# A change to a kernel

A Trainium2 kernel in raw Bass. Each change is traced through the code before it is run; then its result is given, and at the end why.

## The inputs

From the reference program:

~~~python
kernel_name = 'mk_macaron_d2_jaxref_r8_925d19'
~~~

The reference program's inputs, by name, type and shape:

~~~text
L0_attn_X: float32 [2, 1024, 128]
L0_attn_W_KQV: float32 [384, 128]
L0_attn_W_O: float32 [128, 128]
L0_ffn_weight_q: int8 [128, 128]
L0_ffn_weight_scale: float32 [128]
L0_ffn_bias: float32 [128]
L1_attn_w_q: float32 [16, 64, 128]
L1_attn_w_k: float32 [16, 64, 128]
L1_attn_w_v: float32 [16, 64, 128]
L1_attn_w_o: float32 [1024, 128]
L1_ffn_w_gate: int32 [384, 128]
L1_ffn_w_up: int32 [384, 128]
L1_ffn_w_down: int32 [128, 384]
~~~

## The kernel

This version passes the check below. Parts that the changes do not touch are left out, as marked.

~~~python
from contextlib import ExitStack
import concourse.bass as bass
from concourse import mybir
ALU = mybir.AluOpType
ACT = mybir.ActivationFunctionType
AX = mybir.AxisListType
F32 = mybir.dt.float32
BF16 = mybir.dt.bfloat16
F16 = mybir.dt.float16
I32 = mybir.dt.int32
I64 = mybir.dt.int64
P = 128
B = 2
S = 1024
T = S // P
H = 16
D0 = P // H
D1 = 64
HID = 384
HC = HID // P
SLOTS = 8
GH = 4
G = B * H // GH
GB = H // GH
SHIFT_TOP, SHIFT_LOW = 2.0**14, 2.0**3
QK_BOUND = 4096.0
NP = H // 2
LN_EPS = 1e-5
Q_EPS = 1e-6
MAGIC = 1.5 * 2.0**23
SCALE0 = float(D0) ** -0.5
SCALE1 = float(D1) ** -0.5
W_SCALE = 1.0 / 127.0
RING = 3
Q_PARTS = (0, 0, 1, 1, 0, 2)
K_PARTS = (0, 1, 0, 1, 2, 0)
SHIFT_SLOT = 6
def plan_units():
    units = []
    def int_ffn(s):
        for b in range(B):
            units.append((("turn", s, b), "A"))
            units.append((("mm", s, b), "V"))
    def gated_ffn(s):
        for b in range(B):
            units.append((("turn", s, b), "A"))
            for c in range(HC):
                units.append((("up", s, b, c), "AV"))
            units.append((("mm", s, b), "V"))
# ... lines 50 to 65 left out
UNITS = plan_units()
UNIT_AT = {key: n for n, (key, _) in enumerate(UNITS)}
def filled(key):
    return UNIT_AT[key] + 1
def read_by(engine, n):
    return sum(engine in who for _, who in UNITS[: n + 1])
def grouped(widths, heads):
    steps = []
    for t, w in widths:
        n = min(heads, 1 if w > 512 else 2 if w > 256 else 4)
        steps += [(t, j, n) for j in range(0, heads, n)]
    return steps
MAX_WIDTHS = [(t, (t + 1) * P) for t in range(T)]
EXP_WIDTHS = [(t, (T - t) * P) for t in range(T)]
MAX_STEPS, EXP_STEPS = grouped(MAX_WIDTHS, GH), grouped(EXP_WIDTHS, GH)
PAIR_MAXES, PAIR_EXPS = grouped(MAX_WIDTHS, 2), grouped(EXP_WIDTHS, 2)
KT_AT = (4, 10)
AHEAD = 2
def group_steps(exps, maxes, turn_after):
    steps = []
    due = list(MAX_STEPS) if maxes else []
# ... lines 87 to 101 left out
PROJ_AT = {3: "proj_q", 5: "proj_k", 12: "proj_v"}
MAX_FROM, MAX_EACH = 6,2
def pair_steps(exps, maxes, project):
    steps = []
    due = [("max", 1, m, "V") for m in PAIR_MAXES] if maxes else []
# ... lines 107 to 123 left out
    def __init__(self, steps, times=1, after=None):
        self.steps, self.times = steps, times
        self.before = after
        self.n0 = after.n0 + after.times * len(after.steps) if after else 0
        self.c0 = {e: (after.c0[e] + after.times * after.reads(e)) if after else 0 for e in "AV"}
        assert times == 1 or len(steps) % RING == 0
    def reads(self, e, upto=None):
        return sum(s[-1] == e for s in self.steps[:upto])
    def filled(self, k, i):
        return self.n0 + k + 1 + i * len(self.steps)
    def read(self, e, k, i):
        return self.c0[e] + self.reads(e, k + 1) + i * self.reads(e)
    def bank(self, k):
        return 2 * ((self.n0 + k) % RING)
# ... lines 138 to 150 left out
SETS = 3
GROUP_FIRST = Turn(
# ... lines 153 to 156 left out
GROUP_LOOP = Turn(SETS * group_steps(True, True, True), (G - 2) // SETS, GROUP_FIRST)
GROUP_LAST = Turn(group_steps(True, True, False) + group_steps(True, False, False), 1, GROUP_LOOP)
PAIR_FIRST = Turn(
# ... lines 160 to 162 left out
def pair_turns():
    turns, after = [], PAIR_FIRST
    for b in range(B):
        loop = Turn(SETS * pair_steps(True, True, True), (NP - 2) // SETS, after)
        ends = b == B - 1
        last = Turn(pair_steps(True, True, not ends) + pair_steps(True, not ends, not ends)
                    + [("wo", 0, None, "V")], 1, loop)
        turns.append((loop, last))
        after = last
    return turns
PAIR_TURNS = pair_turns()
def macaron_block_kernel(nc, x, w_kqv, w_o0, w_int, w_scale, bias, w_q, w_k, w_v, w_o1, w_gate, w_up,
                         w_down, ident, mask_q, mask_k, head_mask, rope_cos, rope_sin, out):
    ctx = ExitStack()
    with ctx:
        def sb(name, shape, dt=F32):
            return ctx.enter_context(nc.sbuf_tensor(name, shape, dt))
        def sem(name):
            return ctx.enter_context(nc.semaphore(name))
        X = sb("X", [P, B, T, P])
        work = sb("work", [P, 2, B, T, P])
        D = work[:, 0]
        W = work[:, 1]
        XQ = sb("XQ", [P, B, T, P], BF16)
        XQT = sb("XQT", [P, B, S], BF16)
        XT = sb("XT", [P, B, S])
        ffn_h = sb("ffn_h", [P, HC, S])
        big = sb("big", [P, 16384])
        Pr = sb("Pr", [P, 2, GH, S])
# ... lines 192 to 194 left out
        OT = sb("OT", [P, S])
# ... lines 196 to 210 left out
        bias_s = sb("bias_s", [P, P])
# ... lines 212 to 228 left out
        KT = [kt_01[:, 0], kt_01[:, 1], kt_2]
        QT = ffn_h[:, 0].bitcast(BF16).rearrange("p (n s) -> p n s", n=2)
# ... lines 231 to 233 left out
        VS = [vs_01[:, 0], vs_01[:, 1], XQ[:, :, :, :].rearrange("p b t c -> p (b t c)").bitcast(F32).rearrange(
# ... lines 235 to 239 left out
        YT = big[:, 8192:16384].rearrange("p (n s) -> p n s", n=NP)
# ... lines 241 to 244 left out
        V1 = [ffn_h[:, r].rearrange("p (t c) -> p t c", t=T) for r in range(SETS)]
# ... lines 246 to 252 left out
        R = prf[:, 4096:5120].rearrange("p (t c) -> p t c", t=4)
# ... lines 254 to 258 left out
        ps = ctx.enter_context(nc.psum_tensor("ps", [P, 8, 512], F32))
        def banks(b, n):
            return ps[:, b:b + n, :].rearrange("p a c -> p (a c)")
        def ubank(key):
            return 4 * (UNIT_AT[key] % 2)
# ... lines 264 to 267 left out
        norm_ready = sem("norm_ready")
        pe_unit, act_unit, dve_unit = sem("pe_unit"), sem("act_unit"), sem("dve_unit")
        split_done, dups_done, slots_set = sem("split_done"), sem("dups_done"), sem("slots_set")
        ring_filled, ring_act, ring_dve = sem("ring_filled"), sem("ring_act"), sem("ring_dve")
        ring_read = {"A": ring_act, "V": ring_dve}
        shift_ready, acts_laid = sem("shift_ready"), sem("acts_laid")
        v_staged, vs_set = sem("v_staged"), sem("vs_set")
        pv0, acc0_saved = sem("pv0"), sem("acc0_saved")
        pv1, acc1_saved = sem("pv1"), sem("acc1_saved")
        rows_set, w_staged = sem("rows_set"), sem("w_staged")
        bias_added = sem("bias_added")
        wmax_ready, scale_ready, w_scaled = sem("wmax_ready"), sem("scale_ready"), sem("w_scaled")
        high_done, low_done, copy_done = sem("high_done"), sem("low_done"), sem("copy_done")
        shift1_ready = sem("shift1_ready")
        summed = sem("summed")
        y_done = sem("y_done")
        dve_step = sem("dve_step")
# ... lines 285 to 290 left out
        def _(sp):
            for b in range(B):
                sp.dma_start(X[:, b], x_v[:, b]).then_inc(x_in[b], 16)
            sp.dma_start(wkqv_s[:], w_kqv).then_inc(w_in, 16)
            sp.dma_start(cosT, rope_cos).then_inc(w_in, 16)
            sp.dma_start(sinT, rope_sin).then_inc(w_in, 16)
            sp.dma_start(raw_gu[:, 0, :], w_gate).then_inc(w_in, 16)
            sp.dma_start(raw_gu[:, 1, :], w_up).then_inc(w_in, 16)
            sp.dma_start(raw_d, w_down.rearrange("(n p) c -> p n c", p=P)).then_inc(w_in, 16)
            sp.dma_start(wo0_s[:], w_o0).then_inc(w_in, 16)
            for n, w in enumerate((w_q, w_k, w_v)):
                sp.dma_start(wqkv1[:, n, :], w).then_inc(w_in, 16)
            sp.dma_start(wo1_s[:], w_o1.rearrange("(n p) c -> p n c", p=P)).then_inc(w_in, 16)
            for b in range(B):
                sp.wait_ge(dve_unit, read_by("V", UNIT_AT[("mm", 5, b)]))
                sp.dma_start(o_v[:, b], X[:, b]).then_inc(out_done, 16)
            sp.wait_ge(out_done, 16 * B)
        K_LOADS, W_LOADS = 7, 11
        FREE = 2
        START = 1
        @block.gpsimd
        def _(pool):
            g = nc.gpsimd
            def add_bias(s):
                for b in range(B):
                    pool.wait_ge(norm_ready, B * s + b + 1)
                    g.tensor_tensor(X[:, b], X[:, b], bias_s[:].unsqueeze(1).to_broadcast([P, T, P]),
                                    ALU.add).then_inc(bias_added, 1)
            g.memset(Qs[:, :, :, 6:8, :].rearrange("p n t s c -> p (n t) (s c)"), 0.0)
            g.memset(Ks[:, :, :, 6:8, :].rearrange("p n t s c -> p (n t) (s c)"), 0.0).then_inc(slots_set, 1)
            g.memset(vs_01[:], 0.0).then_inc(vs_set, 1)
            pool.wait_ge(slots_set, 1)
            g.memset(Ks[:, :, :, SHIFT_SLOT, :].rearrange("p n t (h d) -> p (n t) h d", h=2)[:, :, :, 0:3],
                     1.0).then_inc(slots_set, 1)
            add_bias(0)
            pool.wait_ge(pe_unit, filled(("turn", 0, B - 1)))
            g.memset(VS[2], 0.0).then_inc(vs_set, 1)
            pool.wait_ge(vs_set, 2)
            for r in range(SETS):
                g.memset(VS[r][:, :, :, D0:D0 + 1].rearrange("p t h c -> p (t h) c"), 1.0).then_inc(vs_set, 1)
            pool.wait_ge(vs_set, 2 + SETS)
            pool.wait_ge(act_unit, read_by("A", UNIT_AT[("qkv", B - 1, 1)]))
            for group in range(G):
                if group >= SETS:
                    pool.wait_ge(pv0, T * (group - SETS + 1) + FREE)
                g.tensor_copy(VS[group % SETS][:, :, :, 0:D0],
                              V0[:, group].rearrange("p t (h d) -> p t h d", h=GH)).then_inc(v_staged, 1)
            pool.wait_ge(ring_filled, GROUP_LAST.filled(len(GROUP_LAST.steps) - 1, 0))
            add_bias(2)
            pool.wait_ge(bias_added, 2 * B)
            for r in range(SETS):
                if r == SETS - 1:
                    pool.wait_ge(pe_unit, filled(("turn", 4, B - 1)))
                g.memset(Q2[r][D1:P], 0.0)
                g.memset(K2[r][D1:P], 0.0).then_inc(rows_set, 1)
                pool.wait_ge(rows_set, 3 * r + 1)
                g.memset(K2[r][D1:D1 + 2], SHIFT_LOW).then_inc(rows_set, 1)
                pool.wait_ge(rows_set, 3 * r + 2)
                g.memset(K2[r][D1:D1 + 1], SHIFT_TOP).then_inc(rows_set, 1)
                pool.wait_ge(rows_set, 3 * r + 3)
            def stage_weights(n, r):
                g.tensor_copy(ws1[:, r], wqkv1[:, 0:2, bass.ds(n * P, P)]).then_inc(w_staged, 1)
            def low_parts(first, start):
                r, pair = first % SETS, first + start
                for n, (low, high) in enumerate(((Q2[r][0:D1], Q1[r]), (K1[r][D1:P], K1[r]))):
                    pool.wait_ge(high_done, 2 * pair + n + 1)
                    for head in range(2):
                        rows = slice(head * D1, (head + 1) * D1)
                        if n or head or first:
                            pool.wait_ge(low_done, 4 * pair + 2 * n + head)
                        if n and head:
                            pool.wait_ge(copy_done, 2 * pair + 2)
                        g.tensor_tensor(low[:, head], qk_raw[rows, n], high[rows, head],
                                        ALU.subtract).then_inc(low_done, 1)
            def pair_turn(turn, i, first, start):
                done = 0
                for k, (kind, h, arg, reader) in enumerate(turn.steps):
                    pair = first + start + done
                    if kind == "exp":
                        t, j, n = arg
                        if (t, j) == (0, 0) and first + done + 2 < B * NP:
                            pool.wait_ge(low_done, 4 * (pair + 2))
                            stage_weights((first + done + 2) % NP + start, (first + done + 2) % SETS)
                            pool.wait_ge(w_staged, pair + 3)
                        elif (t, j) == (0, 0):
                            pool.wait_ge(low_done, 4 * B * NP)
                        if t and j + n == 2:
                            pool.wait_ge(ring_act, turn.read("A", k, i))
                            pool.wait_ge(summed, (T - 1) * pair + t - 1 + START)
                            total = Psum[(first + done) % SETS][:, :, t * P:]
                            g.tensor_tensor(total, total, Pr1[(t - 1) % 3][:, :, 0:(T - t) * P], ALU.add).then_inc(summed, 1)
                    if turn is PAIR_FIRST and kind == "proj_v":
                        low_parts(first + h, 0)
                    if kind == "sums" and first + done + 2 < B * NP:
                        pool.wait_ge(summed, (T - 1) * (pair + 1) + START)
                        low_parts(first + done + 2, start)
                    if kind == "sums":
                        done += 1
            pool.wait_ge(w_scaled, 1)
            pool.wait_ge(rows_set, 3 * SETS)
            stage_weights(0, 0)
            stage_weights(1, 1)
            pool.wait_ge(w_staged, 2)
            pair_turn(PAIR_FIRST, 0, -1, 0)
            for b, (loop, last) in enumerate(PAIR_TURNS):
# ... lines 396 to 399 left out
        def _(act):
            a = nc.scalar
            for dst, src in ((id_s[:], ident), (raw_int, w_int), (wsc_s[:], w_scale), (bias_s[:], bias),
                             (raw_masks[:, 0], mask_q), (raw_masks[:, 1], mask_k), (hm_s[:], head_mask)):
                act.dma_start(dst, src).then_inc(k_in, 16)
            def unit(key):
                act.wait_ge(pe_unit, filled(key))
            def ln_square(s, b):
                act.wait_ge(centred, B * s + b + 1)
                a.activation(W[:, b], D[:, b], ACT.Square).then_inc(squared, 1)
            def ln_root(s, b):
                act.wait_ge(var_ready, B * s + b + 1)
                a.activation(stats[:, 3, b, :], stats[:, 2, b, :], ACT.Sqrt).then_inc(sd_ready, 1)
            def turned(s, b, dst, bf=False):
                key = ("turn", s, b)
                unit(key)
                src = banks(ubank(key), 1).bitcast(BF16) if bf else banks(ubank(key), 2)
                a.activation(dst, src, ACT.Copy).then_inc(act_unit, 1)
            def norm(s):
                for b in range(B):
                    ln_square(s, b)
                for b in range(B):
                    ln_root(s, b)
            def gated(s):
                norm(s)
                for b in range(B):
                    turned(s, b, XT[:, b])
                    for c in range(HC):
                        key = ("up", s, b, c)
                        unit(key)
                        last = ("up", s, b, c - 2) if c >= 2 else ("up", s, b - 1, c + 1) if b else None
                        if last:
                            act.wait_ge(dve_unit, read_by("V", UNIT_AT[last]))
                        a.activation(ffn_g[:, c % 2 if b == 0 else (c + 1) % 2], banks(ubank(key), 2),
                                     ACT.Silu).then_inc(act_unit, 1)
# ... lines 435 to 440 left out
            def copy_values(b, half):
                key = ("qkv", b, half)
                unit(key)
                src = ps[:, ubank(key):ubank(key) + 4, 2 * P:3 * P]
                a.activation(V0[:, b * GB:(b + 1) * GB, 4 * half:4 * half + 4, :].rearrange("p g t c -> p t g c"),
                             src.rearrange("p t (g c) -> p t g c", g=GB), ACT.Copy).then_inc(act_unit, 1)
            def copy_parts(b, half):
                act.wait_ge(split_done, 2 * b + half + 1)
                for stack, parts in ((Qs, Q_PARTS), (Ks, K_PARTS)):
                    for slot, part in enumerate(parts):
                        if slot != parts.index(part):
                            view = stack[:, b * NP:(b + 1) * NP, 4 * half:4 * half + 4]
                            ins = a.activation(view[:, :, :, slot, :], view[:, :, :, parts.index(part), :],
                                               ACT.Copy)
                ins.then_inc(dups_done, 1)
# ... lines 456 to 461 left out
            def group_turn(turn, i, g0):
                base, par = g0
                done = 0
                for k, (kind, ahead, arg, reader) in enumerate(turn.steps):
                    if kind == "heads":
                        done += 1
                        continue
                    if reader != "A":
                        continue
                    slot = banks(turn.bank(k), 2)
                    r = (par + done + ahead) % SETS
                    if kind == "k":
                        act.wait_ge(ring_filled, turn.filled(k, i))
                        for hh in range(2):
                            ins = a.activation(KT[r][:, 2 * arg + hh], slot.bitcast(BF16)[:, 0:S], ACT.Copy,
                                               scale=hm_s[:, hh:hh + 1])
                        ins.then_inc(ring_act, 1)
                    if kind == "exp":
                        t, j, n = arg
                        w = (T - t) * P
                        if j == 0:
                            act.wait_ge(pv0, T * (base + done) + t + 1)
                        act.wait_ge(ring_filled, turn.filled(k, i))
                        src = slot.rearrange("p (n c) -> p n c", n=n)[:, :, 0:w]
                        a.activation(Pr[:, t % 2, j:j + n, 0:w], src, ACT.Exp, scale=SCALE0).then_inc(ring_act, 1)
                        if t == T - 1:
                            act.wait_ge(pv0, T * (base + done + 1) + FREE)
                            a.activation(OT[:], banks(6, 2), ACT.Copy).then_inc(acc0_saved, 1)
# ... lines 490 to 512 left out
            def pair_turn(turn, i, first, start):
                done = 0
                for k, (kind, h, arg, reader) in enumerate(turn.steps):
                    slot = banks(turn.bank(k), 2)
                    if kind in ("proj_q", "proj_k"):
                        n, pair = int(kind == "proj_k"), first + start + done + h
                        if first + done + h > 0:
                            act.wait_ge(low_done, 4 * pair - 2 + 2 * n)
                        act.wait_ge(ring_filled, turn.filled(k, i))
                        a.activation(qk_raw[:, n], slot, ACT.Copy).then_inc(ring_act, 1)
                    if kind == "proj_v":
                        act.wait_ge(ring_filled, turn.filled(k, i))
                        a.activation(V1[(first + done + h) % SETS], slot.rearrange("p (t c) -> p t c", t=T),
                                     ACT.Copy).then_inc(ring_act, 1)
                    if kind == "shift":
                        act.wait_ge(ring_filled, turn.filled(k, i))
                        a.activation(Q2[(first + done + 1) % SETS][D1:D1 + 2, h],
                                     slot.bitcast(F16)[D1:D1 + 2, 0:S], ACT.Copy).then_inc(ring_act, 1)
                    if kind == "exp":
                        t, j, n = arg
                        w, pair = (T - t) * P, first + start + done
                        if j == 0 and (t == 1 or t > 3):
                            behind = max(t - 3, 0)
                            act.wait_ge(pv1, T * pair + behind + (t > 1) + START)
                            act.wait_ge(summed, (T - 1) * pair + behind + START)
                        act.wait_ge(ring_filled, turn.filled(k, i))
                        dst = Pr1[(t - 1) % 3] if t else Psum[(first + done) % SETS]
                        a.activation(dst[:, j:j + n, 0:w], slot.rearrange("p (n c) -> p n c", n=n)[:, :, 0:w],
                                     ACT.Exp, scale=exp_scale[:, 0:1]).then_inc(ring_act, 1)
                        if t == T - 1:
                            act.wait_ge(pv1, T * (pair + 1) + START)
                            act.wait_ge(y_done, pair + START)
                            a.activation(y_raw[:], banks(6, 2), ACT.Copy).then_inc(acc1_saved, 1)
                    if kind == "sums":
                        act.wait_ge(ring_filled, turn.filled(k, i))
                        a.activation(sums_s, slot, ACT.Copy).then_inc(ring_act, 1)
                        done += 1
# ... lines 550 to 556 left out
        def _(dve):
            v = nc.vector
            steps = [0, None, 0]
            def link(ins):
                ins.then_inc(dve_step, 1)
                steps[0] += 1
                dve.wait_ge(dve_step, steps[0] if steps[1] is None else steps[0] + steps[1] * steps[2])
            def small(ap):
                return ap.unsqueeze(2).to_broadcast([P, T, P])
# ... lines 566 to 569 left out
            def centre(s, b):
                if s == 0:
                    dve.wait_ge(x_in[b], 16)
                link(v.reduce_sum(stats[:, 0, b, :], X[:, b], AX.X))
                link(v.tensor_scalar(stats[:, 1, b, :], stats[:, 0, b, :], 1.0 / P, None, ALU.mult))
                v.tensor_tensor(D[:, b], X[:, b], small(stats[:, 1, b, :]), ALU.subtract).then_inc(centred, 1)
            def variance(s, b):
                dve.wait_ge(squared, B * s + b + 1)
                link(v.reduce_sum(stats[:, 0, b, :], W[:, b], AX.X))
                v.tensor_scalar(stats[:, 2, b, :], stats[:, 0, b, :], 1.0 / P, LN_EPS, ALU.mult,
                                ALU.add).then_inc(var_ready, 1)
            def normalise(s, b):
                dve.wait_ge(sd_ready, B * s + b + 1)
                r, t, var = stats[:, 4, b, :], stats[:, 5, b, :], stats[:, 2, b, :]
                link(v.reciprocal(r, stats[:, 3, b, :]))
                link(v.tensor_tensor(t, r, r, ALU.mult))
                link(v.tensor_tensor(t, t, var, ALU.mult))
                link(v.tensor_scalar(t, t, -0.5, 1.5, ALU.mult, ALU.add))
                link(v.tensor_tensor(r, r, t, ALU.mult))
                return v.tensor_tensor(D[:, b], D[:, b], small(r), ALU.mult)
            def norm(s, to_turn=True):
                for b in range(B):
                    centre(s, b)
                for b in range(B):
                    variance(s, b)
                for b in range(B):
                    ins = normalise(s, b)
                    if to_turn:
                        ins.then_inc(norm_ready, 1)
                    else:
                        link(ins)
            def prepare():
                dve.wait_ge(k_in, 16 * K_LOADS)
                v.tensor_copy(idb_s[:], id_s[:])
                v.tensor_copy(idh_s[:], id_s[:])
                v.tensor_copy(mq_s[:], raw_masks[:, 0])
                v.tensor_copy(mk_s[:], raw_masks[:, 1])
                v.tensor_copy(wint_s[:], raw_int.bitcast(I32).rearrange("p (c two) -> p c two", two=2)[:, :, 0]).then_inc(wprep, 1)
                v.tensor_scalar(wsc_s[:], wsc_s[:], 0.5, None, ALU.mult)
                link(v.tensor_scalar(bias_s[:], bias_s[:], 0.5, None, ALU.mult))
            def int_ffn(s):
# ... lines 611 to 613 left out
                for b in range(B):
# ... lines 615 to 619 left out
                    link(v.tensor_scalar(W[:, b], W[:, b], MAGIC, MAGIC, ALU.add, ALU.subtract))
                    v.tensor_scalar(XQ[:, b], W[:, b], 127.0, -128.0, ALU.min, ALU.max).then_inc(norm_ready, 1)
                for b in range(B):
                    key = ("mm", s, b)
                    dve.wait_ge(pe_unit, filled(key))
                    acc = banks(ubank(key), 2).rearrange("p (t c) -> p t c", t=T)
                    for t in range(T):
                        ins = v.scalar_tensor_tensor(W[:, b, t], acc[:, t], stats[:, 7, b, t:t + 1], wsc_s[:],
                                                     ALU.mult, ALU.mult)
                    ins.then_inc(dve_unit, 1)
                    dve.wait_ge(dve_unit, read_by("V", UNIT_AT[key]))
                    dve.wait_ge(bias_added, B * (s // 2) + b + 1)
                    link(v.tensor_tensor(X[:, b], X[:, b], W[:, b], ALU.add))
            def add_to_x(key, b, factor):
                dve.wait_ge(pe_unit, filled(key))
                acc = banks(ubank(key), 2).rearrange("p (t c) -> p t c", t=T)
                v.scalar_tensor_tensor(X[:, b], acc, factor, X[:, b], ALU.mult, ALU.add).then_inc(dve_unit, 1)
                dve.wait_ge(dve_unit, read_by("V", UNIT_AT[key]))
            def gated(s):
                norm(s)
                for b in range(B):
                    for c in range(HC):
                        key = ("up", s, b, c)
                        dve.wait_ge(act_unit, read_by("A", UNIT_AT[key]))
                        dve.wait_ge(pe_unit, filled(key))
                        v.tensor_tensor(ffn_h[:, c], ffn_g[:, c % 2 if b == 0 else (c + 1) % 2],
                                        banks(ubank(key) + 2, 2), ALU.mult).then_inc(dve_unit, 1)
                    add_to_x(("mm", s, b), b, 0.5)
# ... lines 648 to 681 left out
            v.tensor_reduce(wmax[:, 1:2], wqkv1[:, 1], AX.X, ALU.max,
                            apply_absolute_value=True).then_inc(wmax_ready, 1)
            def group_turn(turn, i, base, next_group, par=0):
                done = 0
                for k, (kind, ahead, arg, reader) in enumerate(turn.steps):
                    if reader != "V":
                        continue
                    dve.wait_ge(ring_filled, turn.filled(k, i))
                    slot = banks(turn.bank(k), 2)
                    if kind == "max":
                        t, j, n = arg
                        src = slot.rearrange("p (n c) -> p n c", n=n)[:, :, 0:(t + 1) * P]
                        v.tensor_reduce(mx0[:, t, j:j + n], src, AX.X, ALU.max, negate=True).then_inc(ring_dve, 1)
                        if (t, j + n) == (T - 1, GH):
                            dve.wait_ge(ring_dve, turn.read("V", k, i))
                            view = Qs[:, bass.ds(2 * (next_group + done), 2), :, SHIFT_SLOT, :]
                            view = view.rearrange("p a t (h d) -> p a t h d", h=2)
                            by_pair = [m.rearrange("p t (a h) -> p a t h", a=2) for m in (mx0[:], mr0[:, 0], mr0[:, 1])]
                            link(v.tensor_copy(view[:, :, :, :, 0], by_pair[0]))
                            link(v.tensor_tensor(by_pair[1], by_pair[0], view[:, :, :, :, 0], ALU.subtract))
                            link(v.tensor_copy(view[:, :, :, :, 1], by_pair[1]))
                            link(v.tensor_tensor(by_pair[2], by_pair[1], view[:, :, :, :, 1], ALU.subtract))
                            v.tensor_copy(view[:, :, :, :, 2], by_pair[2]).then_inc(shift_ready, 1)
                    if kind in ("q", "shifted_q"):
                        dst = QT if kind == "q" else QmT[(par + done + ahead) % SETS]
                        v.tensor_copy(dst, slot.bitcast(BF16).rearrange("p (n s) -> p n s", n=2)).then_inc(ring_dve, 1)
                    if kind == "heads":
                        src = slot.rearrange("p (t h c) -> p t h c", t=T, h=GH)
                        link(v.reciprocal(rs0[:], src[:, :, :, D0]))
                        v.tensor_tensor(acts[:, base + done].rearrange("p t (h d) -> p t h d", h=GH),
                                        src[:, :, :, 0:D0], rs0[:].unsqueeze(3).to_broadcast([P, T, GH, D0]),
                                        ALU.mult).then_inc(ring_dve, 1)
                        done += 1
            def looped(times, links, body):
                start = steps[0]
                with dve.Fori(0, times) as i:
                    steps[1:] = [i, links]
                    body(i)
                assert steps[0] == start + links, (steps[0] - start, links)
                steps[:] = [start + links * times, None, 0]
# ... lines 722 to 726 left out
            dve.wait_ge(pe_unit, filled(("wscale",)))
            v.tensor_scalar(wsum[:], ps[:, ubank(("wscale",)), 0:2], 1e-15, None, ALU.max).then_inc(dve_unit, 1)
            dve.wait_ge(dve_unit, read_by("V", UNIT_AT[("wscale",)]))
            link(v.reciprocal(wsum[:], wsum[:]))
# ... lines 731 to 740 left out
            def pair_turn(turn, i, first, start):
                done = 0
                for k, (kind, h, arg, reader) in enumerate(turn.steps):
                    slot = banks(turn.bank(k), 2)
                    if kind in ("proj_q", "proj_k"):
                        n = 2 * (first + start + done + h) + (2 if kind == "proj_k" else 1)
                        r = (first + done + h) % SETS
                        dve.wait_ge(ring_act, turn.read("A", k, i))
                        stack, raw = (Q1[r], qk_raw[:, 0]) if kind == "proj_q" else (K1[r], qk_raw[:, 1])
                        v.tensor_copy(stack[0:D1, 0], raw[0:D1])
                        v.tensor_copy(stack[D1:P, 1], raw[D1:P]).then_inc(high_done, 1)
                        dve.wait_ge(high_done, n)
                        if kind == "proj_q":
                            v.tensor_copy(stack[D1:P, 0], stack[0:D1, 0])
                        else:
                            v.tensor_copy(K2[r][0:D1, 0], stack[0:D1, 0])
                            v.tensor_copy(K2[r][0:D1, 1], stack[D1:P, 1])
                        v.tensor_copy(stack[0:D1, 1], stack[D1:P, 1]).then_inc(copy_done, 1)
                    if kind == "max":
                        t, j, n = arg
                        dve.wait_ge(ring_filled, turn.filled(k, i))
                        src = slot.rearrange("p (n c) -> p n c", n=n)[:, :, 0:(t + 1) * P]
                        v.tensor_reduce(mx1[:, j:j + n, t], src, AX.X, ALU.max, negate=True).then_inc(ring_dve, 1)
                        if (t, j + n) == (T - 1, 2):
                            dve.wait_ge(ring_dve, turn.read("V", k, i))
                            link(v.tensor_scalar(mx1[:], mx1[:], 1 / SHIFT_TOP, None, ALU.mult))
                            link(v.tensor_copy(sh1[:, :, :, 0], mx1[:]))
                            link(v.tensor_tensor(mx1[:], mx1[:], sh1[:, :, :, 0], ALU.subtract))
                            v.tensor_scalar(sh1[:, :, :, 1], mx1[:], SHIFT_TOP / SHIFT_LOW, None,
                                            ALU.mult).then_inc(shift1_ready, 1)
                    if kind == "sums":
                        dve.wait_ge(ring_act, turn.read("A", k, i))
                        link(v.reciprocal(rec_s, sums_s))
                        v.tensor_tensor(YT[:, bass.ds((first + done) % NP + start, 1)].rearrange("p n s -> p (n s)"),
                                        y_raw[:], rec_s, ALU.mult).then_inc(y_done, 1)
                        done += 1
                    if kind == "wo":
                        dve.wait_ge(ring_filled, turn.filled(k, i))
                        half = X[:, first // NP]
                        v.tensor_tensor(half, slot.rearrange("p (t c) -> p t c", t=T), half,
                                        ALU.add).then_inc(ring_dve, 1)
            pair_turn(PAIR_FIRST, 0, -1, 0)
            for b, (loop, last) in enumerate(PAIR_TURNS):
                looped(loop.times, 4 * SETS, lambda i: pair_turn(loop, i, b * NP, SETS * i))
                pair_turn(last, 0, (b + 1) * NP - 2, 0)
            dve.wait_ge(ring_dve, last.read("V", len(last.steps) - 1, 0))
            gated(5)
        @block.tensor
        def _(pe):
            te = nc.tensor
            def unit(key, ring=None):
                n = UNIT_AT[key]
                if n >= 2:
                    for e, s in (("A", act_unit), ("V", dve_unit)):
                        if e in UNITS[n - 2][1]:
                            pe.wait_ge(s, read_by(e, n - 2))
                if ring:
                    for e in "AV":
                        pe.wait_ge(ring_read[e], ring.read(e, len(ring.steps) - 1, 0))
                return ubank(key)
            def turn_half(key, src, ident_ap, bf=False, ring=None):
                b0 = unit(key, ring)
                for t in range(T):
                    if bf:
                        dst = banks(b0, 1).bitcast(BF16)[:, t * P:(t + 1) * P]
                    else:
                        dst = banks(b0, 2)[:, t * P:(t + 1) * P]
                    ins = te.transpose(dst, src(t), ident_ap)
                ins.then_inc(pe_unit, 1)
            def int_ffn(s):
                for b in range(B):
                    pe.wait_ge(norm_ready, B * s + b + 1)
                    turn_half(("turn", s, b), lambda t: XQ[:, b, t], idb_s[:], True)
                    key = ("mm", s, b)
                    b0 = unit(key)
                    pe.wait_ge(act_unit, read_by("A", UNIT_AT[("turn", s, b)]))
                    for t in range(T):
                        ins = te.matmul(banks(b0, 2)[:, t * P:(t + 1) * P], XQT[:, b, t * P:(t + 1) * P],
                                        wint_s[:], start=True, stop=True)
                    ins.then_inc(pe_unit, 1)
            def gated(s):
                for b in range(B):
                    pe.wait_ge(norm_ready, B * s + b + 1)
                    turn_half(("turn", s, b), lambda t: D[:, b, t], id_s[:])
                    for c in range(HC):
# ... lines 826 to 845 left out
            for b in range(B):
                pe.wait_ge(norm_ready, B * 1 + b + 1)
                turn_half(("turn", 1, b), lambda t: D[:, b, t], id_s[:])
            for b in range(B):
# ... lines 850 to 858 left out
            def free_slot(turn, k, i):
                for e, count in turn.freed(k, i):
                    pe.wait_ge(ring_read[e], count)
                return banks(turn.bank(k), 2)
            def scores(slot, off, lhsT, rhs, w, mask, mask_at):
                for c in range(0, w, 512):
                    n = min(512, w - c)
                    diag = c <= mask_at < c + n
                    ins = te.matmul(slot[:, off + c:off + c + n], lhsT, rhs[:, c:c + n], start=True, stop=not diag)
                    if diag:
                        ins = te.matmul(slot[:, off + mask_at:off + mask_at + P], idb_s[:], mask[:],
                                        start=False, stop=True)
                return ins
            def group_turn(turn, i, base, par):
                done = 0
                waiting = None
                def weigh(t, read):
                    gcount = base + done
                    pe.wait_ge(ring_act, read)
                    if t == 0:
                        pe.wait_ge(acc0_saved, gcount)
                        pe.wait_ge(v_staged, gcount + 1)
                    q0 = t * P
                    for bank in range(2):
                        a0, a1 = max(q0, 512 * bank), 512 * (bank + 1)
                        if a0 >= a1:
                            continue
                        for j in range(GH):
                            ins = te.matmul(ps[32 * j:32 * j + 32, 6 + bank, a0 - 512 * bank:512],
                                            VS[(par + done) % SETS][:, t, j], Pr[:, t % 2, j, a0 - q0:a1 - q0],
                                            start=t == 0, stop=t == 4 * bank + 3, tile_position=(0, 32 * j))
                    ins.then_inc(pv0, 1)
                for k, (kind, ahead, arg, reader) in enumerate(turn.steps):
                    g = base + done + ahead
                    r = (par + done + ahead) % SETS
                    if kind == "exp" and arg[:2] == (0, 0):
                        last = [q for q in range(k) if turn.steps[q][0] == "shifted_q"]
                        if last:
                            pe.wait_ge(ring_dve, turn.read("V", last[-1], i))
                        else:
                            pe.wait_ge(ring_dve, turn.c0["V"] + i * turn.reads("V"))
                    if kind == "max" and arg[:2] == (0, 0):
                        last = [q for q in range(k) if turn.steps[q][0] == "q"]
                        for e in "AV":
                            if last:
                                pe.wait_ge(ring_read[e], turn.read(e, last[-1], i))
                            else:
                                pe.wait_ge(ring_read[e], turn.c0[e] + i * turn.reads(e))
                    if kind == "heads":
                        pe.wait_ge(acc0_saved, base + done + 1)
                    if kind == "shifted_q":
                        pe.wait_ge(shift_ready, g + 1)
# ... lines 911 to 928 left out
                                rows = src[:, bass.ds(2 * g + pair, 1), t].rearrange("p n s c -> p (n s c)")
                                ins = te.transpose(dst[:, c:c + P], rows, idb_s[:])
                    if kind == "heads":
                        for t in range(T):
                            ins = te.transpose(slot[:, t * P:(t + 1) * P], OT[:, t * P:(t + 1) * P], id_s[:])
                    ins.then_inc(ring_filled, 1)
                    nxt = turn.steps[k + 1][0] if k + 1 < len(turn.steps) else None
                    if waiting and (kind in ("exp", "shifted_q") or nxt == "heads"):
                        weigh(*waiting)
                        waiting = None
                    if kind == "exp" and arg[1] + arg[2] == GH:
                        waiting = (arg[0], turn.read("A", k, i))
                        if nxt == "heads":
                            weigh(*waiting)
                            waiting = None
                    if kind == "heads":
                        done += 1
            for n in range(2):
                u = UNIT_AT[("qkv", B - 1, 1)] - n
                pe.wait_ge(act_unit, read_by("A", u))
                pe.wait_ge(dve_unit, read_by("V", u))
# ... lines 950 to 966 left out
            pe.wait_ge(wmax_ready, 1)
            te.matmul(ps[:, b0, 0:2], ones_s[:], wmax[:], start=True, stop=True).then_inc(pe_unit, 1)
            int_ffn(2)
            pe.wait_ge(wprep, 2)
            gated(3)
            for b in range(B):
                pe.wait_ge(norm_ready, B * 4 + b + 1)
                turn_half(("turn", 4, b), lambda t: D[:, b, t], id_s[:])
            def pair_turn(turn, i, first, start):
                done = 0
                waiting = None
                def weigh(t, read, r, pair):
                    pe.wait_ge(ring_act, read)
                    if t == 0:
                        pe.wait_ge(acc1_saved, pair + START)
                    q0 = t * P
                    src = Pr1[(t - 1) % 3] if t else Psum[r]
                    for bank in range(2):
                        a0, a1 = max(q0, 512 * bank), 512 * (bank + 1)
                        if a0 >= a1:
                            continue
                        for h in range(2):
                            ins = te.matmul(ps[h * D1:(h + 1) * D1, 6 + bank, a0 - 512 * bank:512],
                                            V1[r][:, t, h * D1:(h + 1) * D1], src[:, h, a0 - q0:a1 - q0],
                                            start=t == 0, stop=t == 4 * bank + 3, tile_position=(0, h * D1))
                    ins.then_inc(pv1, 1)
                def read_before(e, k, kinds):
                    last = [q for q in range(k) if turn.steps[q][0] in kinds]
                    if last:
                        pe.wait_ge(ring_read[e], turn.read(e, last[-1], i))
                    else:
                        pe.wait_ge(ring_read[e], turn.c0[e] + i * turn.reads(e))
# ... lines 999 to 1017 left out
                for k, (kind, h, arg, reader) in enumerate(turn.steps):
                    here = (first + done) % SETS
                    whole = first + start + done
                    if kind == "max" and arg[:2] == (0, 0):
                        pe.wait_ge(low_done, 4 * (whole + 1) + 4)
                        pe.wait_ge(copy_done, 2 * (whole + 1) + 2)
                    if kind == "shift":
                        pe.wait_ge(shift1_ready, whole + 2)
                    if kind == "exp" and arg[:2] == (0, 0):
                        read_before("A", k, ("shift",))
                    if kind == "proj_q":
                        pe.wait_ge(w_staged, whole + h + 1)
                    if kind == "sums":
                        pe.wait_ge(summed, (T - 1) * (whole + 1) + START)
                    if kind == "wo":
                        pe.wait_ge(y_done, whole + START)
                    slot = free_slot(turn, k, i)
                    if kind in ("max", "exp"):
# ... lines 1036 to 1058 left out
                    if kind == "wo":
                        for t in range(T):
                            for n in range(NP):
                                ins = te.matmul(slot[:, t * P:(t + 1) * P], YT[:, n, t * P:(t + 1) * P],
                                                wo1_s[:, n], start=n == 0, stop=n == NP - 1)
                    ins.then_inc(ring_filled, 1)
                    after = turn.steps[k + 1][0] if k + 1 < len(turn.steps) else None
                    if waiting and (kind == "exp" or waiting[0] == T - 1):
                        weigh(*waiting)
                        waiting = None
                    if kind == "exp" and arg[1] + arg[2] == 2:
                        waiting = (arg[0], turn.read("A", k, i), here, whole)
                        if after == "sums":
                            weigh(*waiting)
                            waiting = None
                    if kind == "sums":
                        done += 1
            for n in range(2):
                pe.wait_ge(act_unit, read_by("A", UNIT_AT[("turn", 4, B - 1)] - n))
            pair_turn(PAIR_FIRST, 0, -1, 0)
            pe.wait_ge(rows_set, 3 * SETS)
# ... lines 1080 to 1084 left out
def _constants():
# ... lines 1086 to 1090 left out
    cos = np.tile(np.repeat(np.cos(ang), 2, axis=1), (1, 2 * H))
    sin = np.repeat(np.sin(ang), 2, axis=1)
    sin[:, 0::2] *= -1
    sin = np.tile(sin, (1, 2 * H))
# ... lines 1095 to 1104 left out
def kernel(L0_attn_X, L0_attn_W_KQV, L0_attn_W_O, L0_ffn_weight_q, L0_ffn_weight_scale, L0_ffn_bias,
# ... lines 1106 to 1109 left out
    def lay(a):
        return np.ascontiguousarray(a)
# ... lines 1112 to 1128 left out
    args = [nc.dram_tensor(f"in_{n}_dram", a.shape, mybir.dt.from_np(a.dtype), kind="ExternalInput").ap()
            for n, a in arrays.items()]
    args.append(nc.dram_tensor("out_0_dram", (B * S, P), F32, kind="ExternalOutput").ap())
# ... lines 1132 to 1135 left out
~~~

## The check

Each version is built for the chip and then run in the instruction-level simulator with its race detector on. The run must end, and the outputs must be finite and agree with the reference within bounds. A version can fail by a data race, a semaphore race, a deadlock, NaN or inf, wrong values, a read of memory that it has not written, or a refusal by the build. The simulator fills memory that was never written with NaN and refuses most reads of bytes that still belong to an earlier tile.

## Change 1, to the kernel above

~~~diff
--- before.py
+++ after.py
@@ -871,23 +871,20 @@
                 return ins
             def group_turn(turn, i, base, par):
                 done = 0
-                waiting = None
-                def weigh(t, read):
-                    gcount = base + done
+                due = []
+                def weigh(t, read, bank):
                     pe.wait_ge(ring_act, read)
-                    if t == 0:
+                    if (t, bank) == (0, 0):
+                        gcount = base + done
                         pe.wait_ge(acc0_saved, gcount)
                         pe.wait_ge(v_staged, gcount + 1)
-                    q0 = t * P
-                    for bank in range(2):
-                        a0, a1 = max(q0, 512 * bank), 512 * (bank + 1)
-                        if a0 >= a1:
-                            continue
-                        for j in range(GH):
-                            ins = te.matmul(ps[32 * j:32 * j + 32, 6 + bank, a0 - 512 * bank:512],
-                                            VS[(par + done) % SETS][:, t, j], Pr[:, t % 2, j, a0 - q0:a1 - q0],
-                                            start=t == 0, stop=t == 4 * bank + 3, tile_position=(0, 32 * j))
-                    ins.then_inc(pv0, 1)
+                    a0, a1 = max(t * P, 512 * bank), 512 * (bank + 1)
+                    for j in range(GH):
+                        ins = te.matmul(ps[32 * j:32 * j + 32, 6 + bank, a0 - 512 * bank:512],
+                                        VS[(par + done) % SETS][:, t, j], Pr[:, t % 2, j, a0 - t * P:a1 - t * P],
+                                        start=t == 0, stop=t == 4 * bank + 3, tile_position=(0, 32 * j))
+                    if bank == 1:
+                        ins.then_inc(pv0, 1)
                 for k, (kind, ahead, arg, reader) in enumerate(turn.steps):
                     g = base + done + ahead
                     r = (par + done + ahead) % SETS
@@ -932,15 +929,14 @@
                         for t in range(T):
                             ins = te.transpose(slot[:, t * P:(t + 1) * P], OT[:, t * P:(t + 1) * P], id_s[:])
                     ins.then_inc(ring_filled, 1)
-                    nxt = turn.steps[k + 1][0] if k + 1 < len(turn.steps) else None
-                    if waiting and (kind in ("exp", "shifted_q") or nxt == "heads"):
-                        weigh(*waiting)
-                        waiting = None
+                    nxt = turn.steps[k + 1] if k + 1 < len(turn.steps) else (None,)
+                    if due and kind in ("exp", "max", "k"):
+                        weigh(*due.pop(0))
                     if kind == "exp" and arg[1] + arg[2] == GH:
-                        waiting = (arg[0], turn.read("A", k, i))
-                        if nxt == "heads":
-                            weigh(*waiting)
-                            waiting = None
+                        due += [(arg[0], turn.read("A", k, i), bank) for bank in range(arg[0] // 4, 2)]
+                    while due and (kind == "shifted_q" or nxt[0] == "heads"
+                                   or nxt[0] == "exp" and due[0][0] <= nxt[2][0] - 2):
+                        weigh(*due.pop(0))
                     if kind == "heads":
                         done += 1
             for n in range(2):
@@ -974,22 +970,20 @@
                 turn_half(("turn", 4, b), lambda t: D[:, b, t], id_s[:])
             def pair_turn(turn, i, first, start):
                 done = 0
-                waiting = None
-                def weigh(t, read, r, pair):
+                due = []
+                def weigh(t, bank, read, r, pair):
                     pe.wait_ge(ring_act, read)
-                    if t == 0:
+                    if (t, bank) == (0, 0):
                         pe.wait_ge(acc1_saved, pair + START)
                     q0 = t * P
                     src = Pr1[(t - 1) % 3] if t else Psum[r]
-                    for bank in range(2):
-                        a0, a1 = max(q0, 512 * bank), 512 * (bank + 1)
-                        if a0 >= a1:
-                            continue
-                        for h in range(2):
-                            ins = te.matmul(ps[h * D1:(h + 1) * D1, 6 + bank, a0 - 512 * bank:512],
-                                            V1[r][:, t, h * D1:(h + 1) * D1], src[:, h, a0 - q0:a1 - q0],
-                                            start=t == 0, stop=t == 4 * bank + 3, tile_position=(0, h * D1))
-                    ins.then_inc(pv1, 1)
+                    a0, a1 = max(q0, 512 * bank), 512 * (bank + 1)
+                    for h in range(2):
+                        ins = te.matmul(ps[h * D1:(h + 1) * D1, 6 + bank, a0 - 512 * bank:512],
+                                        V1[r][:, t, h * D1:(h + 1) * D1], src[:, h, a0 - q0:a1 - q0],
+                                        start=t == 0, stop=t == 4 * bank + 3, tile_position=(0, h * D1))
+                    if bank == 1:
+                        ins.then_inc(pv1, 1)
                 def read_before(e, k, kinds):
                     last = [q for q in range(k) if turn.steps[q][0] in kinds]
                     if last:
@@ -1062,15 +1056,14 @@
                                 ins = te.matmul(slot[:, t * P:(t + 1) * P], YT[:, n, t * P:(t + 1) * P],
                                                 wo1_s[:, n], start=n == 0, stop=n == NP - 1)
                     ins.then_inc(ring_filled, 1)
-                    after = turn.steps[k + 1][0] if k + 1 < len(turn.steps) else None
-                    if waiting and (kind == "exp" or waiting[0] == T - 1):
-                        weigh(*waiting)
-                        waiting = None
+                    nxt = turn.steps[k + 1] if k + 1 < len(turn.steps) else (None,)
+                    if due:
+                        weigh(*due.pop(0))
                     if kind == "exp" and arg[1] + arg[2] == 2:
-                        waiting = (arg[0], turn.read("A", k, i), here, whole)
-                        if after == "sums":
-                            weigh(*waiting)
-                            waiting = None
+                        due += [(arg[0], bank, turn.read("A", k, i), here, whole) for bank in range(arg[0] // 4, 2)]
+                    while due and (nxt[0] in ("shift", "sums")
+                                   or nxt[0] == "exp" and due[0][0] <= nxt[2][0] - 3):
+                        weigh(*due.pop(0))
                     if kind == "sums":
                         done += 1
             for n in range(2):
~~~

### Trace

1. Hunks in order.
 - Group `weigh`: one call now covers one bank of one tile, as `weigh(t, read, bank)`. It touches PSUM banks 6 and 7, `Pr`, `VS`, and waits on `ring_act`, `acc0_saved`, `v_staged`. `pv0` is incremented only for bank 1.
 - Group step tail: `waiting` becomes the list `due`. Pops follow "exp", "max" and "k" steps, and a `while` forces drains.
 - Pair `weigh`: the same split, on `Pr1`, `Psum`, `V1`, `acc1_saved`, `pv1`.
 - Pair step tail: one pop after every step, plus a `while` with distance 3 and the kinds "shift" and "sums".
 `group_steps`, `pair_steps` and `freed` are partly left out, so the exact interleaving of steps is not visible. The checks below must hold for any order the printed code allows.

2. Group: which calls are made? `range(arg[0] // 4, 2)` gives banks 0 and 1 for t=0..3, and bank 1 only for t=4..7.
 - The old loop skipped bank 0 when `a0 >= a1`, which is t*128 >= 512, so t>=4. The sets of matmuls agree.
 - For t=3, bank 0: a0=384, a1=512, `Pr` columns 0:128. For t=3, bank 1: a0=512, columns 128:640. For t=7: a0=896, columns 0:128. All are inside width (8-t)*128.
 - Bank 1 occurs for every t, so `pv0` still gains 8 per group. The count is unchanged.

3. Does one increment on bank 1 also cover bank 0's reads? `due` is FIFO and bank 0 is appended before bank 1. The Trainium skill's TensorE page states that MATMULs start and complete in program order, so bank 1's completion follows bank 0's, even with score matmuls in between.

4. Accumulation flags: `start=t == 0` clears bits per bank and quadrant.
 - Bank 6 gets t=0,1,2,3 and bank 7 gets t=0..7, each in order.
 - Each head j owns quadrant 32j. Interleaved score matmuls go to `bank(k) = 2*((n0+k)%3)`, banks 0..5, so they do not clear bits in 6 or 7. Partial sums survive the split.

5. Group, slot reuse: the activation side waits `pv0, T*(base+done)+t+1` at j==0. With FREE=2 already counted, that is weighs 0..t-2, which frees `Pr[:, t % 2]`. Could exp t be filled while weigh t-2 remains in `due`, with the PE then stuck on a ring slot?
 - `nxt[0] == "exp" and due[0][0] <= nxt[2][0] - 2` drains t-2 immediately before any step of exp t, whatever lies between.
 - First trip, t=0: four steps (w=1024, n=1). The last appends (0,·,0),(0,·,1). With no interleaving, after exp(1,0) bank 0 is popped, and after exp(1,1) bank 1. Before exp 2 anything of t=0 is already gone or is drained.
 - Middle, t=4 (w=512, n=2, two steps): before it, t<=2 is drained.
 - Each popped weigh waits for exp t's own read, whose ring slots are already filled and whose own `pv0` need (t-2) precedes it in the FIFO. No cycle.

6. Group, last tile: after exp 7 (one step) the activation engine waits `T*(base+done+1)+FREE`, so it stalls until weigh 7. Could the PE need a later activation read first?
 - Before exp 7, t<=5 is drained. Exp 7 then pops the possible t=6 entry and appends (7,·,1), so only one entry remains.
 - A following "k" step pops it right after its fill. A "max" also pops it, "shifted_q" drains it, and any step before "heads" drains it.
 - "q" does not pop, but its reader is DVE. Its slot needs the reader three back, and the "max" wait on A reads through the last "q" counts only exp increments, issued before the stall, or "k" steps, which pop. The "heads" wait on `acc0_saved` follows the drain. Closed.

7. Names and guards in the group: `gcount` is set only for (0,0), where it is used. `done` changes only after "heads", and `due` is empty by then, so the `VS` index and `base + done` belong to the same group. The waits on `acc0_saved` and `v_staged` precede bank 0 of t=0, and every later write to banks 6 and 7 is behind them on the same queue. Pool's `VS` reuse waits `T*(group-2)+FREE`, whose meaning is unchanged.

8. Pair: the exp steps are 12 (two each for t=0..3, one each for t=4..7). The delicate point is `Psum`: Pool adds exp 1's tile into `Psum`, and weigh 0 reads `Psum`. Pool waits `ring_act` and `summed`, not `pv1`. Can the add overtake a deferred weigh (0, bank 1)?
 - Exp 1 at j==0 waits `pv1 >= T*pair + 0 + 1 + START`, which is weigh 0 complete, now signalled by bank 1. Pool's add needs exp 1's read, so it follows both banks. No race.

9. That same wait raises a liveness question, because the new drain distance 3 does not force weigh 0 before exp 1.
 - Tightest order: E0=exp(0,0), E1=exp(0,1), E2=exp(1,0), E3=exp(1,1). E1 appends two entries. E2 pops bank 0; E3 pops bank 1. E3's slot needs only E0's read with three ring slots, so E3 is issued and weigh 0 completes.
 - A "max" or projection step in between pops sooner. Then E4 pops (1,0), which waits for E3's read, now possible.
 - The PE reaches weigh 0, bank 1 two steps after E1, before any slot wait on E2 (that arises at E5). Closed.

10. Pair, later tiles: exp t for t>3 waits `behind = t-3`, so `pv1 >= T*pair + t-3+1+START`: weighs 0..t-3. The `while` drains t-3 before exp t. Exp 4 uses `Pr1[0]`, last held by t=1; exp 7 also uses slot 0, last held by t=4. The Pool side is covered by the unchanged `summed` wait.

11. Pair, end: with no interleaving, exp 4 pops (3,0), exp 5 pops (3,1), exp 6 pops 4, exp 7 pops 5, leaving [6,7].
 - If "sums" or "shift" is next, both are drained. If another kind is next, each step pops one, so weigh 7 is issued at most two steps after exp 7.
 - The activation engine stalls after exp 7's increment. A slot wait on the first following A step would come three steps after that step, past both pops. "max" waits on `low_done` for pair+1, which Pool produced at an earlier "sums" or "proj_v".
 - "sums" itself waits `summed`, which depends on exp 7's read only.

12. `V1` has no explicit reuse wait. A projection for two pairs ahead overwrites the previous pair's set. The activation engine, in order, already passed `pv1 >= T*(pair+1)+START` of that previous pair before it. `here` and `whole` are stored in the tuple, so a delayed weigh keeps its set.

13. Turn ends: "heads" and "sums" are each preceded by a full drain, so nothing remains in the local `due` at a loop edge, and each `read` expression uses its own `i`. `nxt` falls back to `(None,)`, so `nxt[2]` is touched only for "exp". Operand shapes and `tile_position` are unchanged.

14. Weighing: no fault was found. The riskiest access is bank 1 of weigh 0 reading `Psum` later than before. It is closed by `act.wait_ge(pv1, T * pair + behind + (t > 1) + START)` at t==1, and its liveness by the pop at E3. The remaining doubt is the unprinted interleaving. The forecast is a pass.

Verdict before the run: it passes the check (chance of passing: 88 in 100).

### Result

The version failed with a data race.

~~~text
RaceCondition: Single-core race (core 0)
WRITE(Pr) without proper synchronization with prior op READ(Pr) which is PE instruction #2448, but this WRITE is only synchronized with PE instructions through #2447.
Prior Instruction I-7648 :  PE Matmult wait:S[ring_act]>=R[PE_tmp_7629] out=[dt.float32@ps_set+3584:[[4096, 64], [1, 512]]] in=[dt.float32@Pr_set+512:[[8192, 128], [1, 512]], dt.float32@ffn_h_set:[[3072, 128], [1, 64]]] start_tensor_calc=True stop_tensor_calc=False tile_size=(128, 64) tile_position=(0, 0) 
Current Instruction I-188 :  PL TensorTensor wait:S[summed]>=R[Pool_tmp_185] out=[dt.float32@Pr_set+128:[[8192, 128], [1024, 2], [1, 896]]] in=[dt.float32@Pr_set+128:[[8192, 128], [1024, 2], [1, 896]], dt.float32@Pr_set+4096:[[8192, 128], [1024, 2], [1, 896]]] op=AluOpType.add  update:S[summed]++1
~~~

## Trying a fix

The prior read, PE #2448, is weigh 0, bank 1: `ps_set+3584` is bank 7 and `Pr_set+512` is `Psum[0]`, head 0. The writer is Pool's t=1 add into columns 128 onward. Step 8 miscounts the wait at t==1: both `behind` and `(t > 1)` are 0, leaving `T * pair + START`. The last-tile wait `T * (pair + 1) + START` shows that this covers only the previous pairs' weighs. Pool is ordered only through exp (1,1)'s fill and read. The old code issued weigh 0 whole before that fill. Now exp (1,0) pops bank 0 and exp (1,1) pops bank 1 after its `ring_filled` increment. The drain must empty weigh 0 before exp (1,1), restoring the order without another semaphore wait. The group's `Pr` writes wait on `pv0` directly.

~~~diff
--- before.py
+++ after.py
@@ -1063,5 +1063,5 @@
                         due += [(arg[0], bank, turn.read("A", k, i), here, whole) for bank in range(arg[0] // 4, 2)]
                     while due and (nxt[0] in ("shift", "sums")
-                                   or nxt[0] == "exp" and due[0][0] <= nxt[2][0] - 3):
+                                   or nxt[0] == "exp" and (nxt[2][:2] == (1, 1) or due[0][0] <= nxt[2][0] - 3)):
                         weigh(*due.pop(0))
                     if kind == "sums":
~~~

Before exp (1,1) only entries of t=0 can be in `due`, so with the new test both banks are issued ahead of its fill. Its `ring_filled` increment, the activation read and Pool's `ring_act` wait then order the add after weigh 0. The drain waits only for exp (0,1)'s read, as the passing kernel did there, so no new cycle appears, and `pv1` counts stay. The remaining risk is a second fault in the left-out step order near the turn ends. Chance of passing: 90 in 100.

The patched version passed the check.

The run confirms that draining weigh 0 before exp (1,1) removes the race; the patched version was not run on a chip. The patch cures the fault and keeps the split by bank. It gives up only the freedom to issue weigh 0's bank 1 after that fill. That exp (1,1) pops bank 1 assumes no left-out step in between. Counting weigh 0 in the activation wait at t==1 is another place, untested.

## Why change 1 failed

The rule is in the Trainium skill's architecture page: engines run in parallel and synchronise only through semaphores. Before the change, PE queue order ahead of a fill whose increment was waited for protected the read; no wait ahead of the t=1 add counted weigh 0 itself. A chip could therefore feed the bank 1 matmuls `Psum` values that already include the t=1 tile; whether its timing would do so was not tried.

The trace in hindsight. Step 8 asked the right question and closed it falsely. It wrote the wait as `pv1 >= T*pair + 0 + 1 + START`, taking `(t > 1)` as 1 at t==1.

Step 9 begins from "That same wait", so its liveness question rests on the same error. Its order for adjacent steps is nevertheless right: "E2 pops bank 0; E3 pops bank 1". Set beside Pool's `pool.wait_ge(ring_act, turn.read("A", k, i))`, that order already exposed the gap that the patched version closes.

Step 14 named this very access as the riskiest, but its claim that the wait at t==1 closes it is false: it quoted the expression without evaluating it. For t=4 to 7 step 10's arithmetic holds, because there `(t > 1)` is 1.

To carry over. When a change splits or delays a read on one engine, list every later writer of those bytes and recompute each wait with real values, comparisons such as `(t > 1)` included; protection may have come only from issue order ahead of another signalled instruction.
